# A change to a kernel

A Trainium2 kernel in Tile for eight cores. Each change is traced through the code before it is run; then its result is given, and at the end why.

## The inputs

From the reference program:

~~~python
kernel_name = 'mk_xattn_ffn_d1_seqx_r4_e6dd6f'
~~~

The reference program's inputs, by name, type and shape, before any split over the cores:

~~~text
x: bfloat16 [32, 128, 512]
ctx_2048: bfloat16 [32, 128, 512]
mask_Bx1xSxS_fk0: bfloat16 [32, 1, 128, 128]
L0_xattn_Wq: bfloat16 [512, 512]
L0_xattn_Wk: bfloat16 [512, 512]
L0_xattn_Wv: bfloat16 [512, 512]
L0_xattn_Wo: bfloat16 [512, 512]
L0_xattn_gate: bfloat16 [1, 32, 1, 1]
L0_ffn_router_w: bfloat16 [8, 512]
L0_ffn_w1: bfloat16 [8, 704, 512]
L0_ffn_w2: bfloat16 [8, 512, 352]
~~~

## The kernel

This version passes the check below. Parts that the changes do not touch are left out, as marked.

~~~python
import numpy as np
import ml_dtypes
from contextlib import ExitStack
from concourse import mybir
import concourse.bass as bass
from concourse.replica_groups import get_cc_xor_peer_info
BF = mybir.dt.bfloat16
F32 = mybir.dt.float32
F16 = mybir.dt.float16
ACT = mybir.ActivationFunctionType
ALU = mybir.AluOpType
AX = mybir.AxisListType
ENG = mybir.EngineType
ALLE = (ENG.PE, ENG.Activation, ENG.DVE, ENG.Pool, ENG.SP)
NBLK, NST = 13, 9
SUM_HI, SUM_LO = 1e30, 1e-33
NT = 3
T0 = 1
GROUP = [list(range(8))]
ALLC = ("core_a", "core_b", "hbm")
MT = [(0, 128), (128, 128), (256, 96)]
def input_shard_spec():
    return {
        "x": (ALLC, None, None),
        "ctx_2048": (ALLC, None, None),
        "mask_Bx1xSxS_fk0": (ALLC, None, None, None),
        "L0_ffn_w1": (ALLC, None, None),
        "L0_ffn_w2": (ALLC, None, None),
    }
def _consts():
    inv = 1.0 / 10000.0 ** (np.arange(0, 16, 2, dtype=np.float32) / 16)
    f = np.outer(np.arange(128, dtype=np.float32), inv).astype(np.float32)
    c, s = np.cos(f), np.sin(f)
    cos = np.concatenate([c, c], -1)
    sin = np.concatenate([-s, s], -1)
    rope = np.stack([cos * 0.25, sin * 0.25, cos, sin], 1).astype(np.float32)
    ident = np.eye(128, dtype=np.float32)
    k, m = np.arange(128)[:, None], np.arange(128)[None, :]
    e = np.arange(8)
    tri8 = np.broadcast_to((e[None, :] < e[:, None]).reshape(1, 64), (128, 64))
    cst = np.concatenate([(k < m) * 1.0, np.broadcast_to(m, (128, 128)), tri8, k], 1)
    sel = np.zeros((8, 8, 128), np.float32)
    for i in range(8):
        sel[i, i] = 0.5
    bf = ml_dtypes.bfloat16
    return rope, ident.astype(bf), cst.astype(bf), sel.reshape(8, 1024).astype(bf)
def kernel(tc, ins, outs):
# ... lines 48 to 50 left out
    rope_np, ident_np, cst_np, sel_np = _consts()
    rope_d = nc.inline_tensor(rope_np.reshape(128, 64), "rope_c")
    ident_d = nc.inline_tensor(ident_np, "ident_c")
    cst_d = nc.inline_tensor(cst_np, "cst_c")
    sel_d = nc.inline_tensor(sel_np, "sel_c")
    with ExitStack() as es:
        P1 = es.enter_context(tc.sbuf_pool(name="const", bufs=1))
        W3 = es.enter_context(tc.sbuf_pool(name="work3", bufs=3))
        ea = ExitStack()
        PA = ea.enter_context(tc.sbuf_pool(name="attn", bufs=1))
        WK = ea.enter_context(tc.sbuf_pool(name="work", bufs=2))
        WT = ea.enter_context(tc.sbuf_pool(name="workt", bufs=3))
        ew = ExitStack()
        PSU = es.enter_context(tc.psum_pool(name="psu", bufs=6))
        PSO = es.enter_context(tc.psum_pool(name="pso", bufs=2))
        def sc():
            return PSU.tile([128, 512], F32, name="sc", tag="u")
        def pm():
            return PSU.tile([128, 512], F32, name="pm", tag="u")
        def pmb():
            return PSU.tile([128, 1024], BF, name="pmb", tag="u")
        xs = PA.tile([128, 4, 512], BF, name="xs")
        cs = PA.tile([128, 4, 512], BF, name="cs")
        wq = PA.tile([128, 4, 512], BF, name="wq")
        wk = PA.tile([128, 4, 512], BF, name="wk")
        wv = PA.tile([128, 4, 512], BF, name="wv")
        wo = PA.tile([128, 4, 512], BF, name="wo")
        ident = P1.tile([128, 128], BF, name="ident")
        gt = PA.tile([128, 32], BF, name="gt")
        rope = PA.tile([128, 4, 16], F32, name="rope")
        ms = PA.tile([128, 4, 128], BF, name="ms")
        PW = ew.enter_context(tc.sbuf_pool(name="wts", bufs=1))
        w1 = PW.tile([128, 6, 512], BF, name="w1")
        w2 = PW.tile([128, 4, 352], BF, name="w2")
        w1d, w2d = ins["L0_ffn_w1"], ins["L0_ffn_w2"]
        wr = lambda n: ins[n].rearrange("(k p) n -> p k n", p=128)
        cst = P1.tile([128, 321], BF, name="cst")
        tri, iota, tri8 = cst[:, 0:128], cst[:, 128:256], cst[:, 256:320]
        tokid = P1.tile([128, NT], F16, name="tokid")
        sel = P1.tile([8, 8, 128], BF, name="sel")
        ones = P1.tile([128, 128], BF, name="ones")
        rw = PW.tile([8, 512], BF, name="rw")
        gts = PA.tile([128, 4, 2, 8], F32, name="gts")
        nc.scalar.preload_act_table_set("exp_and_others")
        ld = nc.sync.dma_start
        ld(xs[:, 0, :], x[0, :, :])
        ld(ident[:], ident_d[:])
        ld(cs[:, 0, :], ctx[0, :, :])
        ld(wk[:], wr("L0_xattn_Wk"))
# ... lines 100 to 109 left out
        ld(gt[:], ins["L0_xattn_gate"].rearrange("o h a b -> o (h a b)").broadcast_to([128, 32]))
        ld(rw[:], ins["L0_ffn_router_w"][:, :])
        for b in range(2, 4):
            ld(xs[:, b, :], x[b, :, :])
            ld(cs[:, b, :], ctx[b, :, :])
        ld(wo[:], wr("L0_xattn_Wo"))
        ld(cst[:], cst_d[:])
        ld(sel[:].rearrange("p a b -> p (a b)"), sel_d[:])
        NB = 3
        QA, KA, AKA, VA, AVA = [], [], [], [], []
        nhalf = P1.tile([128, 4], F32, name="nhalf")
        nc.gpsimd.memset(nhalf[:], -0.5)
        nc.gpsimd.memset(ones[:], 1.0)
        for i in range(NB):
            if i < 2:
                eng = (nc.vector, nc.gpsimd)[i]
                q = PA.tile([128, 32, 32], BF, name=f"qa{i}")
                k = PA.tile([128, 32, 32], BF, name=f"ka{i}")
                ak = PA.tile([128, 32, 32], BF, name=f"aka{i}")
# ... lines 129 to 133 left out
            v = PA.tile([128, 32, 17], BF, name=f"va{i}")
            nc.gpsimd.memset(v[:, :, 16:17], 1.0)
            av = PA.tile([128, 32, 17], BF, name=f"ava{i}")
            nc.gpsimd.memset(av[:, :, 16:17], 1.0)
            VA.append(v); AVA.append(av)
        x2 = P1.tile([128, 4, 512], F32, name="x2")
        OH = P1.tile([128, 2, 4, 8], BF, name="OH")
        OM = P1.tile([128, 4, 8], BF, name="OM")
        CW = P1.tile([128, 4, 2], F32, name="CW")
        SL = P1.tile([128, 2, NT], mybir.dt.uint32, name="SL")
        h2T0 = P1.tile([128, 4, 128], BF, name="h2T0")
        cwT = P1.tile([8, 128], BF, name="cwT")
        h2d = nc.dram_tensor("h2d", [NT * 128, 512], BF)
        yd = nc.dram_tensor("yd", [NBLK * 128, 512], BF)
        negM = PA.tile([128, 4], F32, name="negM")
        mk = PA.tile([128, 4], BF, name="mk")
        rcs = PA.tile([128, 4, 4, 2, 8], F32, name="rcs")
        fl = PA.tile([128, 4, 2], F32, name="fl")
        bad = PA.tile([128, 1], F32, name="bad")
        def rstd(mv, n):
            v = WK.tile([128, n], F32, name=f"rv{n}")
            y = WK.tile([128, n], F32, name=f"ry{n}")
# ... lines 156 to 158 left out
        def stats(mv, i, src):
            st = WK.tile([128, 6], F32, name="st")
            nc.vector.bn_stats(st[:], src)
            nc.vector.bn_aggr(mv[:, i, :], st[:])
        def norm(dst, src, mv, rs, i):
            nc.vector.tensor_scalar(dst, src, mv[:, i, 0:1], rs[:, i : i + 1], ALU.subtract, ALU.mult)
        def transpose4(dst, src, eng):
            pt = pmb()
            for k in range(4):
                nc.tensor.transpose(pt[:, k * 128 : k * 128 + 128], src[:, k * 128 : k * 128 + 128], ident[:])
            v = pt[:, :512].rearrange("p (k t) -> p k t", k=4)
            if eng == "act":
                nc.scalar.copy(dst, v)
            else:
                nc.vector.tensor_copy(dst, v)
# ... lines 174 to 187 left out
        def rope_mul(p, c, s):
            qs = WK.tile([128, 32, 16], BF, name="qs")
            nc.scalar.copy(qs[:].rearrange("p h d -> p (h d)"), p[:])
            t1 = WK.tile([128, 32, 16], BF, name="t1")
            t2 = WK.tile([128, 32, 16], BF, name="t2")
# ... lines 193 to 198 left out
        def masks():
# ... lines 200 to 205 left out
            mn = WK.tile([128, 4], F32, name="mn")
# ... lines 207 to 210 left out
        hs = PA.tile([128, 4, 512], BF, name="hs")
        def ln1(b):
            yield [f"x{b}"], "D.7 G.7", []
            mv = WK.tile([128, 1, 2], F32, name="mv1")
            stats(mv, 0, xs[:, b, :])
            rs = rstd(mv, 1)
            yield [], "D.32", [f"hs{b}"]
            norm(hs[:, b, :], xs[:, b, :], mv, rs, 0)
        def front(b):
            i = b % NB
            fe, FE = ("act", "A.5") if b < 2 else ("dve", "D.35")
            f8, F8 = ("act", "A.95") if b < 2 else ("dve", "D.6")
            yield [f"c{b}", f"fa{b - 2}", f"fb{b - 3}", f"bk{b - 3}"], "P.27 " + FE, []
            Q, K, AK = QA[b % 2], KA[b % 2], AKA[b % 2]
            hT = WK.tile([128, 4, 128], BF, name="hT")
            cT = WK.tile([128, 4, 128], BF, name="cT")
            KT = WT.tile([128, 2, 8, 128], BF, name="KT")
            QT = WK.tile([128, 8, 128], BF, name="QT")
            QT2 = WT.tile([128, 8, 128], BF, name="QT2")
            state[b] = (KT, QT, QT2)
            transpose4(cT[:], cs[:, b, :], fe)
            yield ["wk"], "P1.05 A.48", []
            p = proj(cT, wk)
            nc.scalar.copy(AK[:, :, 0:16], p[:].rearrange("p (h d) -> p h d", d=16))
            yield [f"hs{b}"], "P.27 A.48", []
            transpose4(hT[:], hs[:, b, :], "act")
            yield ["wq", "rope"], "P1.05 A.48 G2.4", [f"tq{b}"]
            p = proj(hT, wq)
            tq = rope_mul(p, 0, 1)
            yield [], "P.53 " + F8, [f"kt1{b}"]
            transposeG(KT[:, 1, :, :], AK, 0, 8, f8)
            yield [], "P1.05 A.48 G2.4", [f"tk{b}"]
            p = proj(hT, wk)
            tk = rope_mul(p, 2, 3)
            yield ["wv"], "P1.05 A.48", []
            p = proj(hT, wv)
            nc.scalar.copy(VA[i][:, :, 0:16], p[:].rearrange("p (h d) -> p h d", d=16))
            yield [f"tq{b}", f"fb{b - 2}"], "D.34 P.53 D.6", [f"qt{b}"]
            nc.vector.tensor_tensor(Q[:, :, 0:16], tq[0][:], tq[1][:], ALU.add)
            transposeG(QT[:], Q, 0, 8, "dve")
            yield ["wv"], "P1.05 A.48", []
            p = proj(cT, wv)
            nc.scalar.copy(AVA[i][:, :, 0:16], p[:].rearrange("p (h d) -> p h d", d=16))
            yield [f"tk{b}", "mk"], "D.45 P.53 " + F8, [f"fa{b}"]
            nc.vector.tensor_tensor(K[:, :, 0:16], tk[0][:], tk[1][:], ALU.add)
            nc.vector.tensor_copy(K[:, :, 16:17], mk[:, b : b + 1].unsqueeze(2).broadcast_to([128, 32, 1]))
            transposeG(KT[:, 0, :, :], K, 0, 8, f8)
        def rowmax(b):
            yield [f"qt{b}", f"kt1{b}"], "P.35 D1.2", []
            Q = QA[b % 2]
            KT, QT, QT2 = state[b]
            m = WK.tile([128, 8, 4], F32, name="m")
            def smax(j2):
                ts = [sc(), sc()]
                for g in range(8):
                    for dj in range(2):
                        j = j2 + dj
                        nc.tensor.matmul(ts[dj][:, g * 64 : g * 64 + 64], QT[32 * j : 32 * j + 16, g, :],
                                         KT[32 * j : 32 * j + 16, 1, g, 0:64], start=True, stop=True, skip_group_check=True)
                for dj in range(2):
                    nc.vector.tensor_reduce(m[:, :, j2 + dj], ts[dj][:].rearrange("p (a k) -> p a k", a=8), AX.X, ALU.max)
            smax(0)
            yield [], "P.35 D1.6", [f"m0{b}"]
            smax(2)
            nc.vector.tensor_scalar(Q[:, :, 17], m[:].rearrange("p g j -> p (g j)"), -1.0, -60.0, ALU.mult, ALU.add)
            yield [f"m0{b}"], "P.53 D.6", [f"q0{b}", f"q1{b}", f"fb{b}"]
            transposeG(QT2[:], Q, 0, 8, "dve")
        att4 = cs
        def back(b):
# ... lines 280 to 283 left out
            def scores(u, s):
# ... lines 285 to 295 left out
                for k in range(2):
                    pT = W3.tile([128, 4, 128], BF, name="pT", bufs=4)
# ... lines 298 to 308 left out
            def finish(O, u):
# ... lines 310 to 312 left out
                rg = WK.tile([128, 2, 8], F32, name="rg")
                nc.vector.tensor_tensor(rg[:], rc, gts[:, u], ALU.mult)
                o1 = WK.tile([128, 2, 8, 16], F32, name="o1")
# ... lines 316 to 321 left out
            for n in range(9):
# ... lines 323 to 326 left out
                if n > 0:
# ... lines 328 to 330 left out
                    if s == 0:
                        Ot = PSO.tile([128, 512], F32, name="O")
# ... lines 333 to 341 left out
        def tail(b):
            yield [f"o{b}"], "P.27 A.48", []
            aT = WK.tile([128, 4, 128], BF, name="aT")
            transpose4(aT[:], att4[:, b], "act")
            yield ["wo"], "P1.05 D.6 D.75 D.15 G.7", [f"r{b}"]
            p = proj(aT, wo)
            nc.vector.tensor_tensor(x2[:, b, :], p[:], xs[:, b, :], ALU.add)
            mv = WK.tile([128, 1, 2], F32, name="mv1")
            stats(mv, 0, x2[:, b, :])
            rs = rstd(mv, 1)
            yield [f"r{b}"], "D.46", [f"h{b}"]
            h2 = WK.tile([128, 512], BF, name="h2")
            norm(h2[:], x2[:, b, :], mv, rs, 0)
            yield [f"h{b}"], "P.27 A.48", []
            sp, ti = T0 <= b < T0 + NT, b - T0
            h2T = h2T0
            if sp:
                nc.sync.dma_start(h2d[ti * 128 : ti * 128 + 128, :], h2[:])
                h2T = WK.tile([128, 4, 128], BF, name="h2T")
            transpose4(h2T[:], h2, "act")
            yield ["rT"], "P.13 D.2 D.2 D.2 A.2", [f"e{b}"]
            p = pm()
            for k in range(4):
                nc.tensor.matmul(p[:, :8], h2T[:, k, :], rT[:, k, :], start=(k == 0), stop=(k == 3))
            lg = WK.tile([128, 8], F32, name="lg")
            nc.vector.tensor_copy(lg[:], p[:, :8])
            tp = WK.tile([128, 8], F32, name="tp")
            nc.vector.max(tp[:], lg[:])
            mi = WK.tile([128, 8], mybir.dt.uint32, name="mi")
            nc.vector.max_index(mi[:], tp[:], lg[:])
            mf = WK.tile([128, 2, 1], F32, name="mf")
            nc.vector.tensor_copy(mf[:, :, 0], mi[:, 0:2])
            dl = WK.tile([128, 1], F32, name="dl")
            nc.vector.tensor_tensor(dl[:], tp[:, 1:2], tp[:, 0:1], ALU.subtract)
            ex = WK.tile([128, 1], F32, name="ex")
            nc.scalar.activation(ex[:], dl[:], ACT.Exp)
            yield [f"e{b}"], "D.25 D.2 D.2 D.2", [f"tl{b}"] if sp else []
            nc.vector.tensor_tensor(OH[:, :, b, :], iota[:, 0:8].unsqueeze(1).broadcast_to([128, 2, 8]), mf[:].broadcast_to([128, 2, 8]), ALU.is_equal)
            if sp:
                nc.vector.tensor_tensor(OM[:, b, :], OH[:, 0, b, :], OH[:, 1, b, :], ALU.add)
            yield [f"e{b}"], "D.25 D.2", [] if sp else [f"tl{b}"]
            nc.vector.tensor_scalar(dl[:], ex[:], 1.0, None, ALU.add)
            nc.vector.reciprocal(CW[:, b, 0:1], dl[:])
            nc.vector.tensor_tensor(CW[:, b, 1:2], ex[:], CW[:, b, 0:1], ALU.mult)
            if not sp:
                cf = WK.tile([128, 8], F32, name="cf")
                cw = WK.tile([128, 8], BF, name="cw")
                nc.vector.tensor_scalar(cf[:], OH[:, 0, b, :], CW[:, b, 0:1], None, ALU.mult)
                nc.vector.scalar_tensor_tensor(cw[:], OH[:, 1, b, :], CW[:, b, 1:2], cf[:], ALU.mult, ALU.add)
                pt = pmb()
                nc.tensor.transpose(pt[:8, :128], cw[:], ident[:])
                nc.vector.tensor_copy(cwT[:], pt[:8, :128])
        tok = dict.fromkeys("x0 x1 x2 x3 c0 c1 c2 c3 wk wq wv wo rope w1 w2 ms gt rw ev".split(), 0)
        for b in range(-4, 0):
            for n in ("fa", "fb", "bk"):
                tok[f"{n}{b}"] = 0
        def run(*streams):
            todo = []
            for si, (g, n, t0, d) in enumerate(streams):
                todo += [(t0 + d * (k + 0.5) / n, si) for k in range(n)]
            todo = [si for _, si in sorted(todo)]
            head = [next(st[0]) for st in streams]
            while todo:
                for k, si in enumerate(todo):
                    if head[si] is None or all(n in tok for n in head[si][0]):
                        break
                todo.pop(k)
                if head[si] is not None:
                    for g in head[si][2]:
                        tok[g] = 0
                    head[si] = next(streams[si][0], None)
            assert all(h is None for h in head)
        mine = PW.tile([128, 4352], BF, name="mine")
        every = P1.tile([128, 8, 4352], BF, name="every")
        rT = PA.tile([128, 4, 8], BF, name="rT")
        def weights():
# ... lines 418 to 437 left out
            with tc.collective(replica_groups=GROUP, shared_outs=[every[:]], sems=1) as cc:
                (recv,) = cc.sems
                cc.remote_dma_broadcast_einops(every[:], mine[:], remote_sem=recv, repeat="R p f -> S p R f")
                cc.wait_inc(recv, 16, acquire=[every[:]])
            pt = pmb()
            for k in range(4):
                nc.tensor.transpose(pt[:, k * 8 : k * 8 + 8], rw[:, k * 128 : k * 128 + 128], ident[:8, :8])
            nc.vector.tensor_copy(rT[:].rearrange("p k e -> p (k e)"), pt[:, :32])
        def misc():
            yield ["ms"], "P.27 D.6 D.6 D.1", ["mk"]
            masks()
            yield ["gt"], "A.12", []
            nc.gpsimd.memset(gts[:], 1.0)
            for u in range(4):
                g4, j2 = (u // 2) * 4, (u % 2) * 2
                nc.scalar.activation(gts[:, u, 1, :].rearrange("p (a k) -> p a k", k=2),
                                     gt[:].rearrange("p (g j) -> p g j", j=4)[:, g4 : g4 + 4, j2 : j2 + 2], ACT.Tanh)
            for t in range(NT):
                nc.vector.tensor_scalar(tokid[:, t : t + 1], cst[:, 320:321], 128.0 * t, None, ALU.add)
        ov = xs
        ov0 = P1.tile([128, 512], BF, name="ov0")
        I32, U32 = mybir.dt.int32, mybir.dt.uint32
        regs, idx = {}, {}
        onef = P1.tile([128, 1], F32, name="onef")
        nc.gpsimd.memset(onef[:], 1.0)
        def dispatch():
            yield [f"tl{T0 + t}" for t in range(NT)], "P.2", []
            p = pm()
            for t in range(NT):
                nc.tensor.matmul(p[:, t * 8 : t * 8 + 8], tri, OM[:, T0 + t, :], start=True, stop=(t == 0), skip_group_check=True)
                for u in range(t):
                    nc.tensor.matmul(p[:, t * 8 : t * 8 + 8], ones[:], OM[:, T0 + u, :], start=False, stop=(u == t - 1), skip_group_check=True)
            for t in range(NT):
                nc.tensor.matmul(p[:, NT * 8 : NT * 8 + 8], ones[:], OM[:, T0 + t, :], start=(t == 0), stop=(t == NT - 1), skip_group_check=True)
            rt = PM.tile([128, NT * 8 + 8], F32, name="rt", bufs=1)
            nc.vector.tensor_copy(rt[:], p[:, 0 : NT * 8 + 8])
            rk, tot = rt[:, 0 : NT * 8].rearrange("p (t e) -> p t e", t=NT), rt[:, NT * 8 : NT * 8 + 8]
            nb = PM.tile([128, 1, 8], F32, name="nb", bufs=1)
            nc.vector.tensor_scalar(nb[:, 0, :], tot, 0.5, None, ALU.is_gt)
            g = PM.tile([128, NT, 8], F32, name="g", bufs=1)
            nc.vector.tensor_scalar(g[:], rk, 127.5, None, ALU.is_gt)
            for k in range(1, NT):
                nc.vector.scalar_tensor_tensor(nb[:, 0, :], tot, 128.0 * k + 0.5, nb[:, 0, :], ALU.is_gt, ALU.add)
            bp = PM.tile([128, 2, NT, 8], F32, name="bp", bufs=1)
            for k in range(2, NT):
                nc.vector.scalar_tensor_tensor(g[:], rk, 128.0 * k - 0.5, g[:], ALU.is_gt, ALU.add)
            nc.vector.scalar_tensor_tensor(bp[:, 1, :, :], g[:], -128.0, rk, ALU.mult, ALU.add)
            st8 = PM.tile([128, 8, 8], F32, name="st8", bufs=1)
            nc.vector.tensor_tensor(st8[:], nb[:].broadcast_to([128, 8, 8]), tri8.rearrange("p (a b) -> p a b", a=8), ALU.mult)
            st = PM.tile([128, 1, 8], F32, name="st_", bufs=1)
            nc.vector.tensor_reduce(st[:, 0, :], st8[:], AX.X, ALU.add)
            nc.vector.tensor_tensor(bp[:, 0, :, :], g[:], st[:].broadcast_to([128, NT, 8]), ALU.add)
            pr = PM.tile([128, 2, 2, NT * 8], F32, name="pr", bufs=1)
            for c in range(2):
                nc.vector.tensor_tensor(pr[:, c], bp[:].rearrange("p b t e -> p b (t e)"),
                                        OH[:, c, T0 : T0 + NT, :].rearrange("p t e -> p (t e)").unsqueeze(1).broadcast_to([128, 2, NT * 8]), ALU.mult)
            V = PM.tile([128, 2, 2, NT, 1], F32, name="V", bufs=1)
            nc.vector.tensor_reduce(V[:].rearrange("p c b t o -> p (c b t o)"), pr[:].rearrange("p c b (t e) -> p (c b t) e", e=8), AX.X, ALU.add)
            A = PM.tile([128, 2, NT, 128], F16, name="A", bufs=1)
            B = PM.tile([128, 2, NT, NBLK], F16, name="B", bufs=1)
            for c in range(2):
                nc.vector.tensor_tensor(A[:, c], iota.unsqueeze(1).broadcast_to([128, NT, 128]), V[:, c, 1].broadcast_to([128, NT, 128]), ALU.is_equal)
                nc.vector.tensor_tensor(B[:, c], iota[:, 0:NBLK].unsqueeze(1).broadcast_to([128, NT, NBLK]), V[:, c, 0].broadcast_to([128, NT, NBLK]), ALU.is_equal)
                nc.vector.tensor_tensor(B[:, c], B[:, c], tokid[:].unsqueeze(2).broadcast_to([128, NT, NBLK]), ALU.mult)
            yield [], "P.3 D.2", ["ds"]
            p = pm()
            for c in range(2):
                for t in range(NT):
                    nc.tensor.matmul(p[:, 0:NBLK], A[:, c, t, :], B[:, c, t, :], start=(c + t == 0), stop=(c + t == NT))
            nc.vector.tensor_copy(idx[0][:], p[:, 0:NBLK])
            en = PM.tile([1, 1, 8], F32, name="en", bufs=1)
            nc.vector.tensor_tensor(en[:, 0, :], st[0:1, 0, :], nb[0:1, 0, :], ALU.add)
            le = PM.tile([1, NBLK, 8], F32, name="le", bufs=1)
            nc.vector.tensor_tensor(le[:], en[:].broadcast_to([1, NBLK, 8]), iota[0:1, 0:NBLK].unsqueeze(2).broadcast_to([1, NBLK, 8]), ALU.is_le)
            eb = PM.tile([1, NBLK], F32, name="eb", bufs=1)
            nc.vector.tensor_reduce(eb[:], le[:], AX.X, ALU.add)
            nc.vector.tensor_scalar(ei[:, 0:NBLK], eb[:], 7.0, None, ALU.min)
            nc.vector.tensor_copy(ei[:, NBLK : NBLK + 1], en[:, 0, 7:8])
            nc.vector.scalar_tensor_tensor(SL[:], V[:, :, 0, :, 0], 128.0, V[:, :, 1, :, 0], ALU.mult, ALU.add)
        def gather(X, i):
            X[i] = PM.tile([128, 512], BF, name="xr", bufs=6)
            nc.gpsimd.indirect_dma_start(out=X[i][:], out_offset=None, in_=h2d[:, :],
                                         in_offset=bass.IndirectOffsetOnAxis(ap=idx[0][:, i : i + 1], axis=0))
        def block1(X, XT, G, i):
            wb = every[:, bass.ds(regs[0][i], 1), :]
            pg, pu = sc(), sc()
            for q, p in enumerate((pg, pu)):
                for k in range(4):
                    o = k * 704 + q * 352
                    nc.tensor.matmul(p[:, :352], XT[i][:, k, :], wb[:, 0, o : o + 352], start=(k == 0), stop=(k == 3))
            th = PM.tile([128, 352], BF, name="th")
            nc.scalar.activation(th[:], pg[:, :352], ACT.Tanh, scale=0.5)
            tg = PM.tile([128, 352], BF, name="tg")
            nc.vector.scalar_tensor_tensor(tg[:], th[:], 1.0, pg[:, :352], ALU.add, ALU.mult)
            G[i] = PM.tile([128, 352], BF, name="ga", bufs=3)
            nc.vector.scalar_tensor_tensor(G[i][:], tg[:], 0.5, pu[:, :352], ALU.mult, ALU.mult)
        def gtrans(G, j):
            pt = pmb()
            for m, (o, n) in enumerate(MT):
                nc.tensor.transpose(pt[:n, m * 128 : m * 128 + 128], G[j][:, o : o + n], ident[:])
            gT = PM.tile([128, 3, 128], BF, name="gT")
            nc.vector.tensor_copy(gT[:, 0:2, :], pt[:, 0:256].rearrange("p (m t) -> p m t", m=2))
            nc.vector.tensor_copy(gT[:96, 2, :], pt[:96, 256:384])
            return gT
        def block2(gT, j):
            wb = every[:, bass.ds(regs[0][j], 1), :]
            p = pm()
            for m, (o, n) in enumerate(MT):
                nc.tensor.matmul(p[:], gT[:n, m, :], wb[:n, 0, 2816 + m * 512 : 2816 + m * 512 + 512], start=(m == 0), stop=(m == 2))
            y = PM.tile([128, 512], BF, name="y")
            nc.scalar.copy(y[:], p[:])
            nc.sync.dma_start(yd[j * 128 : j * 128 + 128, :], y[:])
        def blocks(i0, i1, depth=4, hook=None):
            X, XT, G = {}, {}, {}
            def tx(i):
                if i < i1:
                    XT[i] = PM.tile([128, 4, 128], BF, name="xT")
                    transpose4(XT[i][:], X[i], "dve")
            for i in range(i0, min(i0 + depth, i1)):
                gather(X, i)
            tx(i0)
            for i in range(i0, i1 + 2):
                if i + depth < i1:
                    gather(X, i + depth)
                tx(i + 1)
                j = i - 2
                if j == i0 and hook:
                    hook()
                if j >= i0:
                    gT = gtrans(G, j)
                if i < i1:
                    block1(X, XT, G, i)
                if j >= i0:
                    block2(gT, j)
        def combine():
            ys = {}
            for t in range(NT):
                for c in range(2):
                    ys[t, c] = yc = PM.tile([128, 512], BF, name="xr", bufs=6)
                    nc.gpsimd.indirect_dma_start(out=yc[:], out_offset=None, in_=yd[:, :],
                                                 in_offset=bass.IndirectOffsetOnAxis(ap=SL[:, c, t : t + 1], axis=0))
            for t in range(NT):
                b = T0 + t
                for c in range(2):
                    o = x2[:, b, :] if c == 0 else ov[:, b, :]
                    nc.vector.scalar_tensor_tensor(o, ys[t, c][:], CW[:, b, c : c + 1], x2[:, b, :], ALU.mult, ALU.add)
            for t in range(NT):
                send_chunk(tc, cc, T0 + t, T0 + t, full, ov[:, T0 + t, :], outv)
        def dense1():
            for e in range(8):
                yield ["ev", "tl0"], "", []
                ew1 = every[:, e, 0:2816].rearrange("p (k c) -> p k c", k=4)
                p = pm()
                nc.tensor.matmul(p[:, :128], sel[:, e, :], cwT[:], start=True, stop=True)
                cb = W3.tile([128, 128], BF, name="cb")
                nc.scalar.copy(cb[:], p[:, :128])
                for m, (o, n) in enumerate(MT):
                    yield [], "", ["ac"] if (e, m) == (7, 2) else []
                    pg = pm()
                    for q in range(2):
                        for k in range(4):
                            nc.tensor.matmul(pg[:n, q * 128 : q * 128 + 128], ew1[:, k, q * 352 + o : q * 352 + o + n], h2T0[:, k, :],
                                             start=(k == 0), stop=(k == 3), skip_group_check=True)
                    th = W3.tile([128, 128], BF, name="thd")
                    nc.scalar.activation(th[:n, :], pg[:n, 0:128], ACT.Tanh, scale=0.5)
                    tg = W3.tile([128, 128], BF, name="tgd")
                    nc.vector.scalar_tensor_tensor(tg[:n, :], th[:n, :], 1.0, pg[:n, 0:128], ALU.add, ALU.mult)
                    tu = W3.tile([128, 128], BF, name="tud")
                    nc.vector.tensor_tensor(tu[:n, :], tg[:n, :], pg[:n, 128:256], ALU.mult)
                    nc.gpsimd.tensor_tensor(acts[:n, e * 3 + m, :], tu[:n, :], cb[:n, :], ALU.mult)
        def dense2():
            yield ["ac"], "", []
            p = PSO.tile([128, 512], F32, name="O")
            for e in range(8):
                ew2 = every[:, e, 2816:4352].rearrange("p (m c) -> p m c", m=3)
                for m, (o, n) in enumerate(MT):
                    nc.tensor.matmul(p[:], acts[:n, e * 3 + m, :], ew2[:n, m, :],
                                     start=(e == 0 and m == 0), stop=(e == 7 and m == 2))
            nc.vector.tensor_tensor(ov0[:], p[:], x2[:, 0, :], ALU.add)
        def exact(b):
            Q, K, AK, V, AV = QA[0], KA[0], AKA[0], VA[0], AVA[0]
            hT = WK.tile([128, 4, 128], BF, name="hT")
            cT = WK.tile([128, 4, 128], BF, name="cT")
            KT = WT.tile([128, 2, 8, 128], BF, name="KT")
            QT = WK.tile([128, 8, 128], BF, name="QT")
            QT2 = WT.tile([128, 8, 128], BF, name="QT2")
            cb = WK.tile([128, 512], BF, name="h2")
# ... lines 625 to 636 left out
            m = WK.tile([128, 2, 32], F32, name="mx")
# ... lines 638 to 649 left out
            pc = WK.tile([128, 2, 32], BF, name="pc")
# ... lines 651 to 656 left out
            for u in range(4):
                g4, j2 = (u // 2) * 4, (u % 2) * 2
                Ot = PSO.tile([128, 512], F32, name="O")
                O = Ot[:, :272].rearrange("p (s h d) -> p s h d", s=2, d=17)
                for s in range(2):
                    for k in range(2):
# ... lines 663 to 670 left out
                        pT = W3.tile([128, 4, 128], BF, name="pT", bufs=4)
# ... lines 672 to 674 left out
                rg = WK.tile([128, 2, 8], F32, name="rg")
                nc.vector.reciprocal(rg[:], O[:, :, :, 16])
                nc.vector.tensor_tensor(rg[:], rg[:], gts[:, u], ALU.mult)
                o1 = WK.tile([128, 2, 8, 16], F32, name="o1")
# ... lines 679 to 683 left out
        def flagsum():
            yield ["o3"], "", ["bi"]
            p = pm()
            nc.tensor.matmul(p[0:1, 0:1], bad[:], onef[:], start=True, stop=True)
            flags["bi"] = bi = PM.tile([1, 1], I32, name="bi", bufs=1)
            nc.vector.tensor_copy(bi[:], p[0:1, 0:1])
            yield ["bi", "ds"], "", []
            flags["r"] = nc.values_load(bi[0:1, 0:1], engines=ALLE, min_val=0, max_val=65535,
                                        skip_runtime_bounds_check_because="a count of at most 128 * 12 rows")
        def fallback():
            with tc.If(flags["r"] > 0):
                for z in (QA[0], KA[0], AKA[0]):
                    nc.vector.memset(z[:].rearrange("p a b -> p (a b)").bitcast(F32), 0.0)
                nc.vector.memset(KA[0][:, :, 16:19], 1.0)
                nc.vector.memset(AKA[0][:, :, 19:22], 1.0)
                for b in range(4):
                    exact(b)
                for g in [tail(b) for b in range(4)] + [dense1(), dense2(), dispatch()]:
                    for _ in g:
                        pass
        run((ln1(0), 2, 0, 0.01), (front(0), 10, 0.02, 0.7), (ln1(1), 2, 0.1, 0.3), (misc(), 2, 0.35, 0.1), (weights(), 8, 0.3, 0.7), (rowmax(0), 3, 0.7, 0.6),
            (front(1), 10, 0.5, 0.8))
        ew.close()
        PM = ea.enter_context(tc.sbuf_pool(name="moe", bufs=2))
        acts = PM.tile([128, 24, 128], BF, name="acts", bufs=1)
        idx[0] = PM.tile([128, NBLK], U32, name="ix", bufs=1)
        ei = PM.tile([1, NBLK + 1], I32, name="ei", bufs=1)
        full = [nc.dram_tensor(f"full{t}", [8, 128, 512], BF)[:, :, :] for t in range(4)]
        outv = out.rearrange("(r t) p n -> t r p n", r=8)
        with tc.collective(replica_groups=GROUP, shared_outs=full, sems=4) as cc:
            run((back(0), 18, 1.4, 1), (rowmax(1), 3, 1.4, 0.8), (ln1(2), 2, 1.2, 0.3), (front(2), 10, 1.5, 0.8), (back(1), 18, 2.4, 1), (rowmax(2), 3, 2.4, 0.8),
                (ln1(3), 2, 1.9, 0.3), (front(3), 10, 2.4, 0.9), (tail(0), 7, 2.45, 0.6), (back(2), 18, 3.4, 1), (rowmax(3), 3, 3.3, 0.8), (tail(1), 7, 3.45, 0.5),
                (dense1(), 32, 3.3, 1.7), (back(3), 18, 4.3, 1), (tail(2), 7, 4.4, 0.6), (tail(3), 7, 5.3, 0.3), (flagsum(), 2, 5.31, 0.5), (dispatch(), 2, 5.5, 0.3),
                (dense2(), 1, 6, 1))
            fallback()
            with tc.manual_schedule(engines={ENG.PE, ENG.Activation, ENG.DVE, ENG.Pool}):
                _, regs[0] = nc.values_load_multi_w_load_instructions(
                    ei[0:1, 0:NBLK], engines=(ENG.PE,), min_val=0, max_val=7, skip_runtime_bounds_check_because="clamped to 0..7")
                blocks(0, NST, hook=lambda: send_chunk(tc, cc, 0, 0, full, ov0[:], outv))
                used = nc.values_load(ei[0:1, NBLK : NBLK + 1], engines=ALLE, min_val=0, max_val=NBLK,
                                      skip_runtime_bounds_check_because="the number of blocks")
            with tc.If(used > NST):
                blocks(NST, NBLK)
            with tc.manual_schedule(engines={ENG.PE, ENG.Activation, ENG.DVE, ENG.Pool}):
                combine()
        ea.close()
def send_chunk(tc, cc, ch, t, full, src, outv):
    nc = tc.nc
    for arm in tc.SwitchCoreId([ENG.Pool, ENG.SP], n=128):
        r = arm.logical % 8
        if r != 0:
            pi = get_cc_xor_peer_info(arm.logical, r, node_id_4=arm.node_id_4)
            cc.remote_dma(full[t][r, :, :], src, remote_sem=cc.sems[ch], pid=pi.peer_pid,
                          routing_id=pi.peer_routing_id, dma_engine_mask=pi.peer_dma_mask)
        else:
            if ch == 0:
                cc.wait_entry_barrier(synchronizes=full)
            total = 0
            for p in range(1, 8):
                pi = get_cc_xor_peer_info(arm.logical + p, p, node_id_4=arm.node_id_4)
                total += bin(pi.peer_dma_mask).count("1")
            cc.wait_inc(cc.sems[ch], total, acquire=[full[t]])
            nc.sync.dma_start(outv[t, 0, :, :], src)
            nc.sync.dma_start(outv[t, 1:8, :, :], full[t][1:8, :, :])
~~~

## The check

Each version is built for the chip and then run in the instruction-level simulator with its race detector on. The run must end, and the outputs must be finite and agree with the reference within bounds. A version can fail by a data race, a semaphore race, a deadlock, NaN or inf, wrong values, a read of memory that it has not written, or a refusal by the build. The simulator fills memory that was never written with NaN and refuses most reads of bytes that still belong to an earlier tile. Tile gives a tile its slot at its first write; tiles of one tag take their slots in the order in which the code first writes them, while other ready work may be reordered; a deadlock over slots is found when the kernel is built.

## Change 1, to the kernel above

~~~diff
--- before.py
+++ after.py
@@ -12,10 +12,9 @@
 AX = mybir.AxisListType
 ENG = mybir.EngineType
 ALLE = (ENG.PE, ENG.Activation, ENG.DVE, ENG.Pool, ENG.SP)
-NBLK, NST = 13, 9
+NT = 2
+NBLK, NST = 11, 8
 SUM_HI, SUM_LO = 1e30, 1e-33
-NT = 3
-T0 = 1
 GROUP = [list(range(8))]
 ALLC = ("core_a", "core_b", "hbm")
 MT = [(0, 128), (128, 128), (256, 96)]
@@ -39,20 +38,16 @@
     e = np.arange(8)
     tri8 = np.broadcast_to((e[None, :] < e[:, None]).reshape(1, 64), (128, 64))
     cst = np.concatenate([(k < m) * 1.0, np.broadcast_to(m, (128, 128)), tri8, k], 1)
-    sel = np.zeros((8, 8, 128), np.float32)
-    for i in range(8):
-        sel[i, i] = 0.5
     bf = ml_dtypes.bfloat16
-    return rope, ident.astype(bf), cst.astype(bf), sel.reshape(8, 1024).astype(bf)
+    return rope, ident.astype(bf), cst.astype(bf)
 def kernel(tc, ins, outs):
     nc = tc.nc
     x, ctx, mask = ins["x"], ins["ctx_2048"], ins["mask_Bx1xSxS_fk0"]
     out = outs[0]
-    rope_np, ident_np, cst_np, sel_np = _consts()
+    rope_np, ident_np, cst_np = _consts()
     rope_d = nc.inline_tensor(rope_np.reshape(128, 64), "rope_c")
     ident_d = nc.inline_tensor(ident_np, "ident_c")
     cst_d = nc.inline_tensor(cst_np, "cst_c")
-    sel_d = nc.inline_tensor(sel_np, "sel_c")
     with ExitStack() as es:
         P1 = es.enter_context(tc.sbuf_pool(name="const", bufs=1))
         W3 = es.enter_context(tc.sbuf_pool(name="work3", bufs=3))
@@ -87,7 +82,6 @@
         cst = P1.tile([128, 321], BF, name="cst")
         tri, iota, tri8 = cst[:, 0:128], cst[:, 128:256], cst[:, 256:320]
         tokid = P1.tile([128, NT], F16, name="tokid")
-        sel = P1.tile([8, 8, 128], BF, name="sel")
         ones = P1.tile([128, 128], BF, name="ones")
         rw = PW.tile([8, 512], BF, name="rw")
         gts = PA.tile([128, 4, 2, 8], F32, name="gts")
@@ -114,7 +108,6 @@
             ld(cs[:, b, :], ctx[b, :, :])
         ld(wo[:], wr("L0_xattn_Wo"))
         ld(cst[:], cst_d[:])
-        ld(sel[:].rearrange("p a b -> p (a b)"), sel_d[:])
         NB = 3
         QA, KA, AKA, VA, AVA = [], [], [], [], []
         nhalf = P1.tile([128, 4], F32, name="nhalf")
@@ -140,11 +133,8 @@
         OH = P1.tile([128, 2, 4, 8], BF, name="OH")
         OM = P1.tile([128, 4, 8], BF, name="OM")
         CW = P1.tile([128, 4, 2], F32, name="CW")
-        SL = P1.tile([128, 2, NT], mybir.dt.uint32, name="SL")
-        h2T0 = P1.tile([128, 4, 128], BF, name="h2T0")
-        cwT = P1.tile([8, 128], BF, name="cwT")
-        h2d = nc.dram_tensor("h2d", [NT * 128, 512], BF)
-        yd = nc.dram_tensor("yd", [NBLK * 128, 512], BF)
+        h2d = [nc.dram_tensor(f"h2d{g}", [NT * 128, 512], BF) for g in range(2)]
+        yd = [nc.dram_tensor(f"yd{g}", [NBLK * 128, 512], BF) for g in range(2)]
         negM = PA.tile([128, 4], F32, name="negM")
         mk = PA.tile([128, 4], BF, name="mk")
         rcs = PA.tile([128, 4, 4, 2, 8], F32, name="rcs")
@@ -353,11 +343,9 @@
             h2 = WK.tile([128, 512], BF, name="h2")
             norm(h2[:], x2[:, b, :], mv, rs, 0)
             yield [f"h{b}"], "P.27 A.48", []
-            sp, ti = T0 <= b < T0 + NT, b - T0
-            h2T = h2T0
-            if sp:
-                nc.sync.dma_start(h2d[ti * 128 : ti * 128 + 128, :], h2[:])
-                h2T = WK.tile([128, 4, 128], BF, name="h2T")
+            ti = b % NT
+            nc.sync.dma_start(h2d[b // NT][ti * 128 : ti * 128 + 128, :], h2[:])
+            h2T = WK.tile([128, 4, 128], BF, name="h2T")
             transpose4(h2T[:], h2, "act")
             yield ["rT"], "P.13 D.2 D.2 D.2 A.2", [f"e{b}"]
             p = pm()
@@ -375,22 +363,13 @@
             nc.vector.tensor_tensor(dl[:], tp[:, 1:2], tp[:, 0:1], ALU.subtract)
             ex = WK.tile([128, 1], F32, name="ex")
             nc.scalar.activation(ex[:], dl[:], ACT.Exp)
-            yield [f"e{b}"], "D.25 D.2 D.2 D.2", [f"tl{b}"] if sp else []
+            yield [f"e{b}"], "D.25 D.2 D.2 D.2", [f"tl{b}"]
             nc.vector.tensor_tensor(OH[:, :, b, :], iota[:, 0:8].unsqueeze(1).broadcast_to([128, 2, 8]), mf[:].broadcast_to([128, 2, 8]), ALU.is_equal)
-            if sp:
-                nc.vector.tensor_tensor(OM[:, b, :], OH[:, 0, b, :], OH[:, 1, b, :], ALU.add)
-            yield [f"e{b}"], "D.25 D.2", [] if sp else [f"tl{b}"]
+            nc.vector.tensor_tensor(OM[:, b, :], OH[:, 0, b, :], OH[:, 1, b, :], ALU.add)
+            yield [f"e{b}"], "D.25 D.2", []
             nc.vector.tensor_scalar(dl[:], ex[:], 1.0, None, ALU.add)
             nc.vector.reciprocal(CW[:, b, 0:1], dl[:])
             nc.vector.tensor_tensor(CW[:, b, 1:2], ex[:], CW[:, b, 0:1], ALU.mult)
-            if not sp:
-                cf = WK.tile([128, 8], F32, name="cf")
-                cw = WK.tile([128, 8], BF, name="cw")
-                nc.vector.tensor_scalar(cf[:], OH[:, 0, b, :], CW[:, b, 0:1], None, ALU.mult)
-                nc.vector.scalar_tensor_tensor(cw[:], OH[:, 1, b, :], CW[:, b, 1:2], cf[:], ALU.mult, ALU.add)
-                pt = pmb()
-                nc.tensor.transpose(pt[:8, :128], cw[:], ident[:])
-                nc.vector.tensor_copy(cwT[:], pt[:8, :128])
         tok = dict.fromkeys("x0 x1 x2 x3 c0 c1 c2 c3 wk wq wv wo rope w1 w2 ms gt rw ev".split(), 0)
         for b in range(-4, 0):
             for n in ("fa", "fb", "bk"):
@@ -455,12 +434,12 @@
             for t in range(NT):
                 nc.vector.tensor_scalar(tokid[:, t : t + 1], cst[:, 320:321], 128.0 * t, None, ALU.add)
         ov = xs
-        ov0 = P1.tile([128, 512], BF, name="ov0")
         I32, U32 = mybir.dt.int32, mybir.dt.uint32
-        regs, idx = {}, {}
+        regs = {}
         onef = P1.tile([128, 1], F32, name="onef")
         nc.gpsimd.memset(onef[:], 1.0)
-        def dispatch():
+        def dispatch(gr):
+            T0 = gr * NT
             yield [f"tl{T0 + t}" for t in range(NT)], "P.2", []
             p = pm()
             for t in range(NT):
@@ -499,27 +478,28 @@
                 nc.vector.tensor_tensor(A[:, c], iota.unsqueeze(1).broadcast_to([128, NT, 128]), V[:, c, 1].broadcast_to([128, NT, 128]), ALU.is_equal)
                 nc.vector.tensor_tensor(B[:, c], iota[:, 0:NBLK].unsqueeze(1).broadcast_to([128, NT, NBLK]), V[:, c, 0].broadcast_to([128, NT, NBLK]), ALU.is_equal)
                 nc.vector.tensor_tensor(B[:, c], B[:, c], tokid[:].unsqueeze(2).broadcast_to([128, NT, NBLK]), ALU.mult)
-            yield [], "P.3 D.2", ["ds"]
+            yield [], "P.3 D.2", [f"ds{gr}"]
             p = pm()
             for c in range(2):
                 for t in range(NT):
                     nc.tensor.matmul(p[:, 0:NBLK], A[:, c, t, :], B[:, c, t, :], start=(c + t == 0), stop=(c + t == NT))
-            nc.vector.tensor_copy(idx[0][:], p[:, 0:NBLK])
+            nc.vector.tensor_copy(idx[gr][:], p[:, 0:NBLK])
             en = PM.tile([1, 1, 8], F32, name="en", bufs=1)
             nc.vector.tensor_tensor(en[:, 0, :], st[0:1, 0, :], nb[0:1, 0, :], ALU.add)
             le = PM.tile([1, NBLK, 8], F32, name="le", bufs=1)
             nc.vector.tensor_tensor(le[:], en[:].broadcast_to([1, NBLK, 8]), iota[0:1, 0:NBLK].unsqueeze(2).broadcast_to([1, NBLK, 8]), ALU.is_le)
             eb = PM.tile([1, NBLK], F32, name="eb", bufs=1)
             nc.vector.tensor_reduce(eb[:], le[:], AX.X, ALU.add)
-            nc.vector.tensor_scalar(ei[:, 0:NBLK], eb[:], 7.0, None, ALU.min)
-            nc.vector.tensor_copy(ei[:, NBLK : NBLK + 1], en[:, 0, 7:8])
-            nc.vector.scalar_tensor_tensor(SL[:], V[:, :, 0, :, 0], 128.0, V[:, :, 1, :, 0], ALU.mult, ALU.add)
-        def gather(X, i):
-            X[i] = PM.tile([128, 512], BF, name="xr", bufs=6)
-            nc.gpsimd.indirect_dma_start(out=X[i][:], out_offset=None, in_=h2d[:, :],
-                                         in_offset=bass.IndirectOffsetOnAxis(ap=idx[0][:, i : i + 1], axis=0))
-        def block1(X, XT, G, i):
-            wb = every[:, bass.ds(regs[0][i], 1), :]
+            nc.vector.tensor_scalar(ei[gr][:, 0:NBLK], eb[:], 7.0, None, ALU.min)
+            nc.vector.tensor_copy(ei[gr][:, NBLK : NBLK + 1], en[:, 0, 7:8])
+            nc.vector.scalar_tensor_tensor(SL[gr][:], V[:, :, 0, :, 0], 128.0, V[:, :, 1, :, 0], ALU.mult, ALU.add)
+        def gather(gr, X, i):
+            if i not in X:
+                X[i] = PM.tile([128, 512], BF, name="xr", bufs=6)
+            nc.gpsimd.indirect_dma_start(out=X[i][:], out_offset=None, in_=h2d[gr][:, :],
+                                         in_offset=bass.IndirectOffsetOnAxis(ap=idx[gr][:, i : i + 1], axis=0))
+        def block1(gr, XT, G, i):
+            wb = every[:, bass.ds(regs[gr][i], 1), :]
             pg, pu = sc(), sc()
             for q, p in enumerate((pg, pu)):
                 for k in range(4):
@@ -539,81 +519,66 @@
             nc.vector.tensor_copy(gT[:, 0:2, :], pt[:, 0:256].rearrange("p (m t) -> p m t", m=2))
             nc.vector.tensor_copy(gT[:96, 2, :], pt[:96, 256:384])
             return gT
-        def block2(gT, j):
-            wb = every[:, bass.ds(regs[0][j], 1), :]
+        def block2(gr, gT, j):
+            wb = every[:, bass.ds(regs[gr][j], 1), :]
             p = pm()
             for m, (o, n) in enumerate(MT):
                 nc.tensor.matmul(p[:], gT[:n, m, :], wb[:n, 0, 2816 + m * 512 : 2816 + m * 512 + 512], start=(m == 0), stop=(m == 2))
             y = PM.tile([128, 512], BF, name="y")
             nc.scalar.copy(y[:], p[:])
-            nc.sync.dma_start(yd[j * 128 : j * 128 + 128, :], y[:])
-        def blocks(i0, i1, depth=4, hook=None):
-            X, XT, G = {}, {}, {}
+            nc.sync.dma_start(yd[gr][j * 128 : j * 128 + 128, :], y[:])
+        def blocks(gr, i0, i1, depth=4, X=None):
+            X, XT, G = {} if X is None else X, {}, {}
             def tx(i):
                 if i < i1:
                     XT[i] = PM.tile([128, 4, 128], BF, name="xT")
                     transpose4(XT[i][:], X[i], "dve")
+            yield [f"ix{gr}"], "", []
             for i in range(i0, min(i0 + depth, i1)):
-                gather(X, i)
+                if i not in X:
+                    gather(gr, X, i)
             tx(i0)
             for i in range(i0, i1 + 2):
+                yield [], "", [f"y{gr}"] if i == i1 + 1 else []
                 if i + depth < i1:
-                    gather(X, i + depth)
+                    gather(gr, X, i + depth)
                 tx(i + 1)
                 j = i - 2
-                if j == i0 and hook:
-                    hook()
                 if j >= i0:
                     gT = gtrans(G, j)
                 if i < i1:
-                    block1(X, XT, G, i)
+                    block1(gr, XT, G, i)
                 if j >= i0:
-                    block2(gT, j)
-        def combine():
+                    block2(gr, gT, j)
+        def loadregs(gr):
+            _, regs[gr] = nc.values_load_multi_w_load_instructions(
+                ei[gr][0:1, 0:NBLK], engines=(ENG.PE,), min_val=0, max_val=7, skip_runtime_bounds_check_because="clamped to 0..7")
+        def start(gr):
+            yield [f"ds{gr}"], "", [f"ix{gr}"]
+            loadregs(gr)
+        def extra(gr):
+            used = nc.values_load(ei[gr][0:1, NBLK : NBLK + 1], engines=ALLE, min_val=0, max_val=NBLK,
+                                  skip_runtime_bounds_check_because="the number of blocks")
+            with tc.If(used > NST):
+                drain(blocks(gr, NST, NBLK))
+        def drain(g):
+            for _ in g:
+                pass
+        def combine(gr):
+            yield [f"y{gr}"], "", []
             ys = {}
             for t in range(NT):
                 for c in range(2):
-                    ys[t, c] = yc = PM.tile([128, 512], BF, name="xr", bufs=6)
-                    nc.gpsimd.indirect_dma_start(out=yc[:], out_offset=None, in_=yd[:, :],
-                                                 in_offset=bass.IndirectOffsetOnAxis(ap=SL[:, c, t : t + 1], axis=0))
+                    ys[t, c] = yc = PM.tile([128, 512], BF, name="yc", bufs=4)
+                    nc.gpsimd.indirect_dma_start(out=yc[:], out_offset=None, in_=yd[gr][:, :],
+                                                 in_offset=bass.IndirectOffsetOnAxis(ap=SL[gr][:, c, t : t + 1], axis=0))
             for t in range(NT):
-                b = T0 + t
+                b = gr * NT + t
+                yield [], "", []
                 for c in range(2):
                     o = x2[:, b, :] if c == 0 else ov[:, b, :]
                     nc.vector.scalar_tensor_tensor(o, ys[t, c][:], CW[:, b, c : c + 1], x2[:, b, :], ALU.mult, ALU.add)
-            for t in range(NT):
-                send_chunk(tc, cc, T0 + t, T0 + t, full, ov[:, T0 + t, :], outv)
-        def dense1():
-            for e in range(8):
-                yield ["ev", "tl0"], "", []
-                ew1 = every[:, e, 0:2816].rearrange("p (k c) -> p k c", k=4)
-                p = pm()
-                nc.tensor.matmul(p[:, :128], sel[:, e, :], cwT[:], start=True, stop=True)
-                cb = W3.tile([128, 128], BF, name="cb")
-                nc.scalar.copy(cb[:], p[:, :128])
-                for m, (o, n) in enumerate(MT):
-                    yield [], "", ["ac"] if (e, m) == (7, 2) else []
-                    pg = pm()
-                    for q in range(2):
-                        for k in range(4):
-                            nc.tensor.matmul(pg[:n, q * 128 : q * 128 + 128], ew1[:, k, q * 352 + o : q * 352 + o + n], h2T0[:, k, :],
-                                             start=(k == 0), stop=(k == 3), skip_group_check=True)
-                    th = W3.tile([128, 128], BF, name="thd")
-                    nc.scalar.activation(th[:n, :], pg[:n, 0:128], ACT.Tanh, scale=0.5)
-                    tg = W3.tile([128, 128], BF, name="tgd")
-                    nc.vector.scalar_tensor_tensor(tg[:n, :], th[:n, :], 1.0, pg[:n, 0:128], ALU.add, ALU.mult)
-                    tu = W3.tile([128, 128], BF, name="tud")
-                    nc.vector.tensor_tensor(tu[:n, :], tg[:n, :], pg[:n, 128:256], ALU.mult)
-                    nc.gpsimd.tensor_tensor(acts[:n, e * 3 + m, :], tu[:n, :], cb[:n, :], ALU.mult)
-        def dense2():
-            yield ["ac"], "", []
-            p = PSO.tile([128, 512], F32, name="O")
-            for e in range(8):
-                ew2 = every[:, e, 2816:4352].rearrange("p (m c) -> p m c", m=3)
-                for m, (o, n) in enumerate(MT):
-                    nc.tensor.matmul(p[:], acts[:n, e * 3 + m, :], ew2[:n, m, :],
-                                     start=(e == 0 and m == 0), stop=(e == 7 and m == 2))
-            nc.vector.tensor_tensor(ov0[:], p[:], x2[:, 0, :], ALU.add)
+                send_chunk(tc, cc, b, b, full, ov[:, b, :], outv)
         def exact(b):
             Q, K, AK, V, AV = QA[0], KA[0], AKA[0], VA[0], AVA[0]
             hT = WK.tile([128, 4, 128], BF, name="hT")
@@ -687,7 +652,7 @@
             nc.tensor.matmul(p[0:1, 0:1], bad[:], onef[:], start=True, stop=True)
             flags["bi"] = bi = PM.tile([1, 1], I32, name="bi", bufs=1)
             nc.vector.tensor_copy(bi[:], p[0:1, 0:1])
-            yield ["bi", "ds"], "", []
+            yield ["bi"], "", []
             flags["r"] = nc.values_load(bi[0:1, 0:1], engines=ALLE, min_val=0, max_val=65535,
                                         skip_runtime_bounds_check_because="a count of at most 128 * 12 rows")
         def fallback():
@@ -698,34 +663,40 @@
                 nc.vector.memset(AKA[0][:, :, 19:22], 1.0)
                 for b in range(4):
                     exact(b)
-                for g in [tail(b) for b in range(4)] + [dense1(), dense2(), dispatch()]:
-                    for _ in g:
-                        pass
+                for g in [tail(b) for b in range(4)] + [dispatch(0), dispatch(1)]:
+                    drain(g)
+                loadregs(0)
+                drain(blocks(0, 0, NBLK))
+                for i in XB:
+                    gather(1, XB, i)
         run((ln1(0), 2, 0, 0.01), (front(0), 10, 0.02, 0.7), (ln1(1), 2, 0.1, 0.3), (misc(), 2, 0.35, 0.1), (weights(), 8, 0.3, 0.7), (rowmax(0), 3, 0.7, 0.6),
             (front(1), 10, 0.5, 0.8))
         ew.close()
         PM = ea.enter_context(tc.sbuf_pool(name="moe", bufs=2))
-        acts = PM.tile([128, 24, 128], BF, name="acts", bufs=1)
-        idx[0] = PM.tile([128, NBLK], U32, name="ix", bufs=1)
-        ei = PM.tile([1, NBLK + 1], I32, name="ei", bufs=1)
+        idx = [PM.tile([128, NBLK], U32, name=f"ix{g}", bufs=1) for g in range(2)]
+        ei = [PM.tile([1, NBLK + 1], I32, name=f"ei{g}", bufs=1) for g in range(2)]
+        SL = [PM.tile([128, 2, NT], U32, name=f"sl{g}", bufs=1) for g in range(2)]
+        XB = {}
+        def ahead():
+            yield ["ds1"], "", []
+            for i in range(4):
+                gather(1, XB, i)
         full = [nc.dram_tensor(f"full{t}", [8, 128, 512], BF)[:, :, :] for t in range(4)]
         outv = out.rearrange("(r t) p n -> t r p n", r=8)
         with tc.collective(replica_groups=GROUP, shared_outs=full, sems=4) as cc:
             run((back(0), 18, 1.4, 1), (rowmax(1), 3, 1.4, 0.8), (ln1(2), 2, 1.2, 0.3), (front(2), 10, 1.5, 0.8), (back(1), 18, 2.4, 1), (rowmax(2), 3, 2.4, 0.8),
                 (ln1(3), 2, 1.9, 0.3), (front(3), 10, 2.4, 0.9), (tail(0), 7, 2.45, 0.6), (back(2), 18, 3.4, 1), (rowmax(3), 3, 3.3, 0.8), (tail(1), 7, 3.45, 0.5),
-                (dense1(), 32, 3.3, 1.7), (back(3), 18, 4.3, 1), (tail(2), 7, 4.4, 0.6), (tail(3), 7, 5.3, 0.3), (flagsum(), 2, 5.31, 0.5), (dispatch(), 2, 5.5, 0.3),
-                (dense2(), 1, 6, 1))
+                (back(3), 18, 4.3, 1), (tail(2), 7, 4.4, 0.6), (dispatch(0), 2, 3.9, 0.3), (start(0), 1, 4.3, .01), (tail(3), 7, 5.3, 0.3), (blocks(0, 0, NST), NST + 3, 5.31, 1.5),
+                (flagsum(), 2, 5.4, 0.4), (dispatch(1), 2, 5.62, 0.2), (ahead(), 1, 5.9, 0.1))
+            extra(0)
             fallback()
             with tc.manual_schedule(engines={ENG.PE, ENG.Activation, ENG.DVE, ENG.Pool}):
-                _, regs[0] = nc.values_load_multi_w_load_instructions(
-                    ei[0:1, 0:NBLK], engines=(ENG.PE,), min_val=0, max_val=7, skip_runtime_bounds_check_because="clamped to 0..7")
-                blocks(0, NST, hook=lambda: send_chunk(tc, cc, 0, 0, full, ov0[:], outv))
-                used = nc.values_load(ei[0:1, NBLK : NBLK + 1], engines=ALLE, min_val=0, max_val=NBLK,
-                                      skip_runtime_bounds_check_because="the number of blocks")
-            with tc.If(used > NST):
-                blocks(NST, NBLK)
+                loadregs(1)
+                tok["ix1"] = 0
+                run((blocks(1, 0, NST, X=XB), NST + 3, 0, 1), (combine(0), 3, 0.25, 0.4))
+            extra(1)
             with tc.manual_schedule(engines={ENG.PE, ENG.Activation, ENG.DVE, ENG.Pool}):
-                combine()
+                drain(combine(1))
         ea.close()
 def send_chunk(tc, cc, ch, t, full, src, outv):
     nc = tc.nc
~~~

### Trace

**Step 1. Hunks in order.**
- Constants: NT 3→2, NBLK/NST 13/9→11/8, global `T0` gone.
- `_consts`, `sel_d`, `sel` and its load: removed.
- `SL`, `h2T0`, `cwT`: gone from P1. `h2d` and `yd` become lists of two DRAM tensors, 256 and 1408 rows.
- `tail`: every batch stores h2, takes a WK `h2T` and writes OM. The cf/cw/cwT path is gone.
- `ov0` and the dict `idx` are gone; `dispatch(gr)` has a local `T0`.
- `gather`, `block1`, `block2`, `blocks`: group index added, and `blocks` is now a generator taking an optional X.
- New: `loadregs`, `start`, `extra`, `drain`, and a generator `combine` with tag `yc` (bufs 4). `dense1` and `dense2` are removed.
- `flagsum` drops its "ds" token. `fallback` redoes group 0 and refills XB.
- Main: idx/ei/SL lists in PM, `XB`, `ahead`, new streams, manual regions rearranged.

**Step 2. Do 11 blocks suffice?** A group holds 256 tokens × 2 choices = 512 rows over 8 experts. The largest sum of ceilings is 8 + floor((512−8)/128) = 8+3 = 11. The old value follows the same rule: 8 + floor(760/128) = 13. Per expert, tot ≤ 256, so `nb` counts tot>0.5 and tot>128.5, at most 2. Rank is at most 255, so `rk > 127.5` alone gives g; `range(2, NT)` is empty and rightly so. The last matmul has c+t = 1+1 = 2 = NT, so `stop=(c + t == NT)` falls on it. Beyond 8 blocks, `extra` runs 8..10.

**Step 3. Indices in both groups.** Group 1 has T0=2, so `OM[:, T0 + t, :]` reads batches 2 and 3, and `OH[:, c, T0 : T0 + NT, :]` reads 2:4 of 4. `tail(b)` writes rows `ti = b % NT` of `h2d[b // NT]`: batch 3 gives h2d[1] rows 128..255. `tokid` holds k + 128t with t in 0..1, matching those rows. The DVE writes `SL[gr]`, and combine reads `SL[gr][:, c, t : t + 1]` with b = gr·NT + t. Agreed.

**Step 4. Names and definition order.** idx, ei, SL, XB and PM are assigned in `kernel` after the closures are defined, but before the second `run`, the first caller of `dispatch`, `gather` and `start`. `U32` precedes its use. No printed line keeps `sel`, `cwT`, `h2T0`, `ov0`, `acts` or global `T0`. The partly omitted functions were not edited.

**Step 5. Yield counts against stream counts.** blocks(·,0,8): one yield, then i = 0..9, total 11 = NST+3. tail: 7. dispatch: 2. start: 1. ahead: 1. flagsum: 2. combine: 1+2 = 3. The closing `assert all(h is None ...)` holds. Tokens: tl0, tl1 → ds0 → ix0 → blocks(0) → y0; tl2, tl3 → ds1 → ahead. `ix1` is set by hand. y0 is set at i=9 of the first run, before combine(0) starts. No token lacks a provider.

**Step 6. Are dispatch's bufs=1 tiles shared by two groups safe?** st, nb, V, A and B cross dispatch's yield. Could dispatch(1) allocate between the halves of dispatch(0)? Its first yield needs tl2 and tl3, near 5.6; dispatch(0)'s second half has no condition and is nominal at 4.125. `run` takes the earliest eligible entry, so the second half comes first. SL, idx and ei are per group.

**Step 7. Tag xr across `ahead`, six slots.** blocks(0) steps fall at 5.378, 5.515, 5.651, 5.787, 5.923, 6.06. By 5.923 (i=3), tiles 0..7 are gathered and tx(0)..tx(4) issued. `ahead` is at 5.95: tiles 8..11 take slots of tiles 2, 3, 4 and 5. Tile 5's reader is tx(5), traced at i=4, after the gather that wants its slot. Is that a cycle? tx(5) needs PE, DVE, xT and a `u` slot, none dependent on XB. This region is not manual, and ready work may pass a waiting gather. The other `u` tiles before it, those of blocks(0)'s own steps among them, belong to code that does not read XB. It resolves.

**Step 8. xr inside `extra(0)`.** Four XB tiles are live until blocks(1), so two slots remain, while blocks(0,8,11) asks for three gathers before `tx(i0)`. The third must wait for block 8's tile. Its only reader is tx(8), inside the same If and independent of the third gather. The slot comes from a free pool, and the If is outside `manual_schedule`, so tx(8) may be scheduled first. After it a slot frees, and again after tx(9). No cycle. This is the tightest place in the change. In `fallback`, blocks(0,0,11) likewise has two slots, each released by the preceding tx; `for i in XB` then rewrites the existing tiles without allocating.

**Step 9. xr in the manual region, where order is fixed.** Step 0 skips gathers, since `if i not in X`, and runs tx(0). Then i=0 takes gather 4, i=1 gather 5, filling six. combine(0)'s first part falls at 0.317, before i=2 at 0.318: four `yc` gathers into four slots. Gather 6 needs XB[0]'s slot, read by tx(0), already ahead on PE; gather 7 needs XB[1]'s. No Pool instruction waits for later Pool work.

**Step 10. Could send_chunk block Pool or SP?** Its first call is at 0.45, after gather 7 at 0.409, so no blocks(1) gather stands behind core 0's wait. y stores on SP may stand behind it on core 0, delaying `y` slots; the other cores only send and never wait on core 0's blocks, so increments arrive. Channels run 0, 1, 2, 3, so the `ch == 0` entry barrier still comes first, each semaphore once. The source `ov[:, 0, :]` is xs; its readers in ln1 and tail precede combine, and Tile orders the overwrite.

**Step 11. Registers.** `start(0)` loads 11 PE registers in the scheduled run, after `ei[0]` is written by DVE; block matmuls use them. Previously this load sat in a manual region. flagsum already does a values_load in the scheduled run. Whether the scheduler tracks the register operands depends on builder behaviour not printed; it is a residual risk. regs[1] is loaded before blocks(1), and fallback reloads regs[0] before using it.

**Step 12. Values, space, legality.** Batch 0 now takes the routed path; the 0.5 stays in `tg[:], 0.5`, replacing sel's 0.5. CW is computed for all b. Combine writes x2 with choice 0, then ov with choice 1 plus x2, the right sum. Padding blocks gather row 0 and are never selected by SL. Space: yc adds 4096 B, against removal of acts (6144), sel (2048), h2T0, ov0 and four W3 tags; it shrinks. GpSimd touches no PSUM in the new code. Rows of yd beyond the used blocks are not indexed.

**Step 13. Weighing.** No certain fault appeared. The riskiest new access is the gather of three xr tiles in `extra(0)` while XB holds four slots; tx(8), `transpose4(XT[i][:], X[i], "dve")`, in the same If closes it by freeing a slot. Next comes PE register loading in a scheduled region. The forecast is a pass, with deadlock at build as the chief alternative.

Verdict before the run: it passes the check (chance of passing: 71 in 100).

### Result

The version deadlocked.

~~~text
concourse.bass_interp.DeadlockException: Deadlock detected!
Tile xr_2438 (needed by I-2437, BassTileConditionalBlock from kernel.py::562) is waiting for a slot of tag 'xr' (without tag= or offset=, a tile's tag is its name) of pool 'moe' (bufs=6); only 4 of that tag's slots are held (by xr_2245, xr_2249, xr_2253, xr_2257), but this control-flow block can't start until as many are free as its body uses.
If the tiles on a line above must be live at the same time, raise bufs= for their tag or give some of them another tag.
Core 0, ins I-2561, BassTileConditionalBlock from kernel.py::659 deadlocked waiting for instruction I-2560, InstDMACopy from kernel.py::529 to complete in instruction I-2561
Core 0, ins I-2561, BassTileConditionalBlock from kernel.py::659 deadlocked waiting for instruction I-2441, InstDMACopy from kernel.py::499 to complete in instruction I-2561
Core 0, ins I-2561, BassTileConditionalBlock from kernel.py::659 deadlocked waiting for instruction I-2445, InstDMACopy from kernel.py::499 to complete in instruction I-2561
Core 0, ins I-2561, BassTileConditionalBlock from kernel.py::659 deadlocked waiting for instruction I-2546, InstDMACopy from kernel.py::529 to complete in instruction I-2561
Core 0, ins I-2561, BassTileConditionalBlock from kernel.py::659 deadlocked waiting for instruction I-2552, InstTensorCopy from kernel.py::519 to start in instruction I-2561
Core 0, ins I-2561, BassTileConditionalBlock from kernel.py::659 deadlocked waiting for instruction I-2521, InstActivation from kernel.py::509 to start in instruction I-2561
Core 0, ins I-2561, BassTileConditionalBlock from kernel.py::659 deadlocked waiting for instruction I-2559, InstTensorCopy from kernel.py::528 to start in instruction I-2561
Core 0, ins I-2561, BassTileCondit
~~~

## Trying a fix

The message says that the conditional block I-2437 needs a slot for xr_2438 while xr_2245, xr_2249, xr_2253 and xr_2257 hold four of the six `xr` slots, and that such a block starts only when as many slots are free as its body uses. `ahead` fills four `xr` tiles of `XB`, kept until `blocks(1, 0, NST, X=XB)`. `extra(0)` then traces `blocks(0, NST, NBLK)`, whose gathers 8, 9 and 10 take three tiles; 6 - 4 = 2 are free. Step 8 let `tx(8)` free one inside, but the block never starts. `fallback` also makes eleven gathers while `XB` is live. The rest of the message is cut. A repair must keep the prefetched tiles out of that tag; a tag in `ahead` serves both blocks, where a larger `bufs=` would depend on each body's demand.

~~~diff
--- before.py
+++ after.py
@@ -681,4 +681,5 @@
             yield ["ds1"], "", []
             for i in range(4):
+                XB[i] = PM.tile([128, 512], BF, name="xa", bufs=4)
                 gather(1, XB, i)
         full = [nc.dram_tensor(f"full{t}", [8, 128, 512], BF)[:, :, :] for t in range(4)]
~~~

`gather` finds `XB[i]` present and only writes it, so four `xa` slots hold the prefetch and all six `xr` slots are free before both conditional blocks. The new tag costs 4 * 1024 = 4096 bytes per partition, less than `acts` at 6144 gave back, though `yc` takes 4096 too; the removed const and work3 tiles cover the rest. Faults hidden so far could lie in the PE registers of `fallback` or in the second manual region. A pass is likelier than not. Chance of passing: 73 in 100.

The patched version passed the check.

The run confirms that, with the `XB` tiles under tag `xa`, both conditional blocks can start and no further fault shows in the check; it was not run on a chip. The patch cures the fault for the check and keeps the prefetch, for 4096 bytes per partition. The "must" of the try is too strong: the message also offers a larger `bufs=`. The "eleven gathers" of `fallback` are not eleven slots held at once.

## Why change 1 failed

The deciding rule is the message's own: a control-flow block "can't start until as many are free as its body uses". A slot freed inside the body cannot help it start. The body of `extra(0)` uses three, since `range(i0, min(i0 + depth, i1))` is `range(8, 11)`. Before the change no `xr` tile was live across a `tc.If`: `blocks(0, NST, ...)` had consumed its tiles before `blocks(NST, NBLK)`.

On a chip. The build stops while the instructions are being ordered, so no program exists and nothing reaches a chip.

The trace in hindsight. Step 8 went wrong. It found the place and the numbers, then closed it with "After it a slot frees, and again after tx(9). No cycle." It assumed that the body of an If takes slots one at a time and may start with too few. The body is placed as one unit.

The same step's claim for `fallback`, "each released by the preceding tx", does not follow the code order: `blocks(0, 0, NBLK)` issues four gathers before its first `tx`, against two free slots, though ready work may pass a waiting gather there. Whether that block would have failed by itself is not run. Step 13 repeated the false closure, though it ranked this access first and deadlock as the alternative.

The arithmetic of steps 5, 7 and 9 recounts correctly. Step 11's worry about registers is not what the message reports, and the patched version keeps those loads.

To carry over. When a change keeps prefetched tiles live across an If whose body allocates the same tag and does not use them, subtract the held tiles from `bufs` and compare the remainder with the number of that tag's tiles that the body uses (at most `bufs`). Later tiles of the body may reuse slots that it frees (in the patched version the body of `fallback` gathers eleven `xr` tiles with six slots), but slots released inside the body do not help it to start.
